# A change to a kernel

A Trainium2 kernel in raw Bass for eight cores. Each change is traced through the code before it is run; then its result is given, and at the end why.

## The inputs

From the reference program:

~~~python
kernel_name = 'mk_seq_preln_d1_jaxref_2048_846929'
def setup_inputs(seed: int = 0):
    np.random.seed(seed)
    _w = jnp.asarray
    def _L0_attn_setup():
        import jax, jax.numpy as jnp
        import numpy as np
        B, T, D, S = (4, 4096, 2048, 2048)
        EPS = 1e-05
        def _rmsnorm(x, w, eps):
            var = jnp.mean(jnp.square(x), axis=-1, keepdims=True)
            return x * jax.lax.rsqrt(var + eps) * w
        def _linear_scan(f, z):
            def step(h, fz):
                f_t, z_t = fz
                h = f_t * h + z_t
                return (h, h)
            h0 = jnp.zeros((f.shape[0], f.shape[2]), dtype=f.dtype)
            fT = jnp.swapaxes(f, 0, 1)
            zT = jnp.swapaxes(z, 0, 1)
            _, hs = jax.lax.scan(step, h0, (fT, zT))
            return jnp.swapaxes(hs, 0, 1)
        key = jax.random.key(seed)
        ks = jax.random.split(key, 10)
        sd = 1.0 / np.sqrt(D)
        ss = 1.0 / np.sqrt(S)
        return {'x': jax.random.normal(ks[0], (B, T, D), dtype=jnp.float32), 'rms_w': jnp.ones((D,), dtype=jnp.float32), 'Wf_w': jax.random.uniform(ks[1], (S, D), minval=-sd, maxval=sd, dtype=jnp.float32), 'Wf_b': jax.random.uniform(ks[2], (S,), minval=-sd, maxval=sd, dtype=jnp.float32), 'Wzg_w': jax.random.uniform(ks[3], (S, D), minval=-sd, maxval=sd, dtype=jnp.float32), 'Wz_w': jax.random.uniform(ks[4], (S, D), minval=-sd, maxval=sd, dtype=jnp.float32), 'Wga_w': jax.random.uniform(ks[5], (S, D), minval=-sd, maxval=sd, dtype=jnp.float32), 'Wgb_w': jax.random.uniform(ks[6], (S, D), minval=-sd, maxval=sd, dtype=jnp.float32), 'Wout_w': jax.random.uniform(ks[7], (D, S), minval=-ss, maxval=ss, dtype=jnp.float32), 'Wout_b': jax.random.uniform(ks[8], (D,), minval=-ss, maxval=ss, dtype=jnp.float32)}
    _L0_attn_in = _L0_attn_setup()
    def _L0_ffn_setup():
        import jax, jax.numpy as jnp
        import numpy as np
        TOPK = 2
        key = jax.random.key(seed)
        ks = jax.random.split(key, 6)
        B, T, H, S, r, ad = (2, 4096, 2048, 32, 16, 32)
        h = jax.random.normal(ks[0], (B, T, H), dtype=jnp.float32)
        Wr = jax.random.normal(ks[1], (S, H), dtype=jnp.float32) * 0.02
        U = jax.random.normal(ks[2], (S, H, r), dtype=jnp.float32) * 0.02
        V = jax.random.normal(ks[3], (S, r, H), dtype=jnp.float32) * 0.02
        attr = jax.random.normal(ks[4], (S, ad), dtype=jnp.float32) * 0.02
        Wa = jax.random.normal(ks[5], (1, ad), dtype=jnp.float32) * 0.02
        return {'h': h, 'Wr': Wr, 'U': U, 'V': V, 'attr': attr, 'Wa': Wa}
    _L0_ffn_in = _L0_ffn_setup()
    _d = {
        "L0_attn_x": _L0_attn_in["x"],
        "L0_attn_rms_w": _L0_attn_in["rms_w"],
        "L0_attn_Wf_w": _L0_attn_in["Wf_w"],
        "L0_attn_Wf_b": _L0_attn_in["Wf_b"],
        "L0_attn_Wzg_w": _L0_attn_in["Wzg_w"],
        "L0_attn_Wz_w": _L0_attn_in["Wz_w"],
        "L0_attn_Wga_w": _L0_attn_in["Wga_w"],
        "L0_attn_Wgb_w": _L0_attn_in["Wgb_w"],
        "L0_attn_Wout_w": _L0_attn_in["Wout_w"],
        "L0_attn_Wout_b": _L0_attn_in["Wout_b"],
        "L0_ffn_Wr": _L0_ffn_in["Wr"],
        "L0_ffn_U": _L0_ffn_in["U"],
        "L0_ffn_V": _L0_ffn_in["V"],
        "L0_ffn_attr": _L0_ffn_in["attr"],
        "L0_ffn_Wa": _L0_ffn_in["Wa"],
    }
    _x0 = _d["L0_attn_x"]
    _d["L0_attn_x"] = jax.random.normal(jax.random.fold_in(jax.random.key(seed), 1), (8, 2048, 2048), dtype=_x0.dtype)
    del _x0
    return _d
~~~

## The kernel

This version passes the check below. Parts that the changes do not touch are left out, as marked.

~~~python
import numpy as np
from contextlib import ExitStack
import concourse.bass as bass
import concourse.mybir as mybir
from concourse.bass_utils import run_bass_kernel_spmd
F32 = mybir.dt.float32
BF16 = mybir.dt.bfloat16
AF = mybir.ActivationFunctionType
ALU = mybir.AluOpType
AX = mybir.AxisListType
EPS = 1e-5
D = T = S = 2048
NE, R, AD = 32, 16, 32
KD = 16
NC = 16
NJ = 8
H = 512
GA, GB, ZG, Z, F = range(5)
A11, S3, A12, A22, S1, S2, S4 = range(7)
B11, T4, B21, B22, T1, T2, T3 = range(7)
BANK_A, BANK_D, BANK_B, BANK_C = range(4)
PRODUCTS = (("P1", A11, B11, BANK_A), ("P6", S2, T2, BANK_D), ("P7", S3, T3, BANK_B),
            ("P5", S1, T1, BANK_C), ("P2", A12, B21, BANK_A), ("P4", A22, T4, BANK_B),
            ("P3", S4, B22, BANK_C))
BANK_OF = {"11": BANK_A, "22": BANK_D, "21": BANK_B, "12": BANK_C}
STEPS = [(p, b, sc) for p, b in ((GA, 0), (GB, 0), (ZG, 0), (GA, 1), (GB, 1), (ZG, 1), (Z, 0), (Z, 1), (F, 0), (F, 1))
# ... lines 27 to 41 stand in the diff
    return 4 * ((g + 1) % 2)
def quarter(step):
    return str(step[1] + 1) + str(step[2] + 1)
def tr_bank(c):
    return 4 + 2 * (c % 2)
def dve_blocks(c):
    return 8 * (c % 2)
class Signal:
    def __init__(self, sem, known, step=1):
        self.sem, self.known, self.step = sem, known, step
        self.n = 0
        self.table = {}
    def mark(self, *key):
        self.n += self.step
        self.table[key] = self.n
        return self.step
    def at(self, *key):
        return self.known[key] if self.known else self.step
def build_program():
    return emit_program(emit_program({})[1])[0]
def emit_program(tables):
    nc = bass.Bass("TRN2", target_bir_lowering=False)
    x_h = nc.dram_tensor("x", [T, D], F32, kind="ExternalInput")
    wp_h = nc.dram_tensor("wp", [5 * NJ * 128, 4096], F32, kind="ExternalInput")
    wo_h = nc.dram_tensor("wo", [4 * 128, KD * 512], F32, kind="ExternalInput")
    u_h = nc.dram_tensor("u", [128, KD * 512], F32, kind="ExternalInput")
# ... lines 68 to 75 left out
    out_h = nc.dram_tensor("out", [T, D], F32, kind="ExternalOutput")
# ... lines 77 to 81 left out
    E = es.enter_context
    aop = E(nc.sbuf_tensor("aop", [128, 2 * 7 * 8 * H], BF16))
    wset = E(nc.sbuf_tensor("wset", [128, 3 * 7 * 1024], BF16))
    cu = E(nc.sbuf_tensor("cu", [128, 6 * H], F32))
# ... lines 86 to 88 left out
    fh = E(nc.sbuf_tensor("fh", [128, 4 * 1024], BF16))
    idbf = E(nc.sbuf_tensor("idbf", [128, 128], BF16))
    rmsw = E(nc.sbuf_tensor("rmsw_s", [128, KD], F32))
    wfb = E(nc.sbuf_tensor("wfb_s", [128, KD], F32))
    wr_sb = E(nc.sbuf_tensor("wr_sb", [128, KD * NE], BF16))
# ... lines 94 to 97 left out
    stats = E(nc.sbuf_tensor("stats", [128, 2 * 24], F32))
    lnp = E(nc.sbuf_tensor("lnp", [128, NC * 12], F32))
    l2 = E(nc.sbuf_tensor("l2", [128, 2 * 8], F32))
    rt = E(nc.sbuf_tensor("rt", [128, 2 * 16], F32))
    top8 = E(nc.sbuf_tensor("top8", [128, 2 * 8], F32))
    zap = E(nc.sbuf_tensor("zap", [128, 2 * NE], F32))
    msk = E(nc.sbuf_tensor("msk", [128, 2 * NE], F32))
    pexp = E(nc.sbuf_tensor("pexp", [128, 2 * NE], F32))
    g0 = E(nc.sbuf_tensor("g0", [128, 2 * NE], F32))
    junk = E(nc.sbuf_tensor("junk", [128, 2 * NE], F32))
    ps = [E(nc.psum_tensor(f"ps{i}", [128, 512], F32)) for i in range(8)]
# ... lines 109 to 127 left out
    u_sb = aop1[:, 8192:16384]
    v_sb = aop1[:, 16384:24576]
    h2t = [aop0[:, 24576:26624], aop0[:, 26624:28672]]
    x1 = [aop1[:, 24576:28672].bitcast(F32), cu[:, 0:2048], wset[:, 17408:21504].bitcast(F32),
# ... lines 132 to 134 left out
    h2 = [wset[:, 4096:6144], wset[:, 11264:13312]]
    gu = [wset[:, 6144:6656], wset[:, 6656:7168]]
    xin2 = [wset[:, 7168:11264].bitcast(F32), fh[:].bitcast(F32)]
    gut = [cu[:, 2048:2304].bitcast(BF16), cu[:, 2304:2560].bitcast(BF16)]
    psb = [p[:].bitcast(BF16) for p in ps]
    sc_ps = ps[7][:, 0:NE]
    gut_ps = psb[7][:, 512:1024]
# ... lines 142 to 153 left out
    uv_ld = [signal(f"uv_ld{n}", 16) for n in range(2)]
    b_ld = signal("b_ld", 16)
    g_ld = [signal(f"g_ld{b}", 16) for b in range(2)]
    x2_ld = [signal(f"x2_ld{b}", 16) for b in range(2)]
    out_st = [signal(f"out_st{b}", 16) for b in range(4)]
    pe_aw = signal("pe_aw")
    pe_tr = signal("pe_tr")
    pe_prod = signal("pe_prod")
    pe_wout = signal("pe_wout")
    pe_h2t = signal("pe_h2t")
    pe_route = signal("pe_route")
    pe_v = signal("pe_v")
# ... lines 166 to 172 left out
    act_ln2 = signal("act_ln2")
    act_route = signal("act_route")
# ... lines 175 to 179 left out
    dve_gate = signal("dve_gate")
    dve_x1 = signal("dve_x1")
    dve_ln2 = signal("dve_ln2")
    dve_route = signal("dve_route")
    dve_out = signal("dve_out")
# ... lines 185 to 189 left out
                e.wait_ge(pe_prod.sem, pe_prod.at(LAST[m - 3], "P3"))
# ... lines 191 to 196 left out
            e.wait_ge(act_ln.sem, act_ln.at("shift", c))
# ... lines 198 to 201 left out
        e.dma_start(out=idbf[:], in_=id_h[:, :]).then_inc(idbf_ld.sem, idbf_ld.mark("all"))
# ... lines 203 to 210 left out
                e.dma_start(out=wr_sb[:], in_=wr_h[:, :]).then_inc(wr_ld.sem, wr_ld.mark("all"))
# ... lines 212 to 218 left out
                e.dma_start(out=vb_h[:, :], in_=v_h[:, :]).then_inc(cast_st.sem, cast_st.mark("all"))
    def sync_program(e):
# ... lines 221 to 228 left out
        for j in range(NJ - 1):
            for i in range(2):
                for b in range(2):
                    e.wait_ge(dve_gate.sem, dve_gate.at(j, i, "gated", b))
# ... lines 233 to 235 left out
        for b in range(2):
            e.wait_ge(g_st[b].sem, g_st[b].at(NJ - 2))
        e.wait_ge(pe_prod.sem, pe_prod.at(LAST[NSET - 3], "P3"))
        load_g(e, 0)
        e.wait_ge(dve_gate.sem, dve_gate.at(NJ - 1, Z, 1, "12"))
        e.dma_start(out=bout, in_=woutb_h[:, :].to_broadcast([128, D])).then_inc(b_ld.sem, b_ld.mark("all"))
        e.wait_ge(pe_prod.sem, pe_prod.at(LAST[NSET - 2], "P3"))
        load_x2(e, 0)
        e.wait_ge(pe_prod.sem, pe_prod.at(NG - 1, "P3"))
        e.dma_start(out=wo_sb[3], in_=wob_h[384:512, :]).then_inc(wo_ld[3].sem, wo_ld[3].mark("all"))
        e.dma_start(out=u_sb, in_=ub_h[:, :]).then_inc(uv_ld[0].sem, uv_ld[0].mark("all"))
        e.wait_ge(dve_gate.sem, dve_gate.at(NJ - 1, 1, "gated", 1))
        load_x2(e, 1)
        load_g(e, 1)
        e.dma_start(out=v_sb, in_=vb_h[:, :]).then_inc(uv_ld[1].sem, uv_ld[1].mark("all"))
        for c in range(NC):
            if c + 2 < NC:
                e.wait_ge(dve_x1.sem, dve_x1.at(c, 3))
                load_x2(e, c + 2)
            if c % 2 == 1 and c // 2 + 2 < 8:
                e.wait_ge(pe_wout.sem, pe_wout.at(c, 3))
                if c == 3:
                    for b in range(2, 4):
                        e.wait_ge(g_st[b].sem, g_st[b].at(NJ - 2))
                load_g(e, c // 2 + 2)
# ... lines 261 to 267 stand in the diff
        e.dma_start(out=xin2[c % 2], in_=x_h[c * 128:(c + 1) * 128, :]
                    ).then_inc(x2_ld[c % 2].sem, x2_ld[c % 2].mark(c))
    def load_g(e, q):
        e.dma_start(out=gin[q % 2], in_=gs_h[q * 128:(q + 1) * 128, :]
                    ).then_inc(g_ld[q % 2].sem, g_ld[q % 2].mark(q))
    def store_out(e, c):
        e.wait_ge(dve_out.sem, dve_out.at(c, 3))
        e.dma_start(out=out_h[c * 128:(c + 1) * 128, :], in_=x1[c % 4]
                    ).then_inc(out_st[c % 4].sem, out_st[c % 4].mark(c))
    def wait_evac(e, c):
        if dve_blocks(c):
            e.wait_ge(dve_ev.sem, dve_ev.at(c))
        e.wait_ge(act_ev.sem, act_ev.at(c, KD - 1))
    def tensor_program(e):
        def transpose_x(c):
# ... lines 283 to 285 left out
            for k in range(KD):
                ins = e.transpose(psb[tr_bank(c) + k // 8][:, (k % 8) * 128:(k % 8 + 1) * 128],
                                  xn0[c % 3][:, k * 128:(k + 1) * 128], idbf[:])
            ins.then_inc(pe_tr.sem, pe_tr.mark(c))
        def step(h):
            p, b, sc = STEPS[h]
            if b == 0 and sc == 0:
# ... lines 293 to 295 left out
            elif h == 0:
                e.wait_ge(act_aw.sem, act_aw.at("all"))
            out = ps[step_bank(h)][:]
            for k in range(KD):
                ins = e.matmul(out, w_op(p, ((B11, T4), (B21, B22))[k // 8][sc])[:, (k % 8) * 128:(k % 8 + 1) * 128],
                               a_op(0, ((A11, A12), (S3, A22))[b][k // 8])[:, (k % 8) * H:(k % 8 + 1) * H],
                               start=(k == 0), stop=(k == KD - 1))
            ins.then_inc(pe_prod.sem, pe_prod.mark("step", p, b, sc))
        def product(g, name, op, wop, bank):
# ... lines 305 to 307 left out
            for kk in range(8):
                ins = e.matmul(out, w_op(m, wop)[:, kk * 128:(kk + 1) * 128],
# ... lines 310 to 324 left out
        e.wait_ge(const_ld.sem, const_ld.at("all"))
        e.matmul(ps[0][:, 0:NE], wat[:, :], attrt[:, :], start=True, stop=True
                 ).then_inc(pe_aw.sem, pe_aw.mark("all"))
        e.wait_ge(idbf_ld.sem, idbf_ld.at("all"))
# ... lines 329 to 337 left out
        for g in range(NG):
            j, p, i = GROUPS[g]
            m = SET_OF[g]
            for name, op, wop, bank in PRODUCTS:
                if name == "P1":
                    e.wait_ge(w_ld[m % 3].sem, w_ld[m % 3].at(m))
                    if g == 0:
                        wait_evac(e, NC - 2)
                        wait_evac(e, NC - 1)
                    bank_free(g, "11")
                elif name == "P6":
# ... lines 349 to 352 left out
                elif name == "P7":
# ... lines 354 to 357 left out
                elif name == "P5":
                    bank_free(g, "12")
                elif name == "P2":
                    e.wait_ge(act_c1.sem, act_c1.at(g))
                elif name == "P4":
                    e.wait_ge(dve_tsum.sem, dve_tsum.at(m, "T4"))
                    e.wait_ge(dve_u.sem, dve_u.at(g, "u3"))
                elif name == "P3":
                    if g in (0, 5):
                        e.wait_ge(dve_ssum.sem, dve_ssum.at(i, "S4"))
# ... lines 368 to 426 stand in the diff
            e.wait_ge(g_ld[(c // 2) % 2].sem, g_ld[(c // 2) % 2].at(c // 2))
        e.wait_ge(act_bias.sem, act_bias.at(c, n))
        gt = gin[(c // 2) % 2]
        for k in range(KD):
            if k == KD - 2 and n == 0 and c in (0, 8):
                e.wait_ge(dve_gate.sem, dve_gate.at(NJ - 1, c // 8, "gated", 1))
            if k < KD - 2:
                tokens = gt[:, k * 256 + (c % 2) * 128:k * 256 + (c % 2 + 1) * 128]
            else:
                tokens = state_of(og, c // 8, k - KD + 2)[:, (c % 8) * 128:(c % 8 + 1) * 128]
            ins = e.matmul(ps[n][:], tokens,
                           wo_sb[n][:, k * 512:(k + 1) * 512], start=False, stop=(k == KD - 1),
                           skip_group_check=True)
        ins.then_inc(pe_wout.sem, pe_wout.mark(c, n))
    def scalar_program(e):
        def scale_of(c):
            w = lnp[:, c * 12:(c + 1) * 12]
            e.wait_ge(dve_ln.sem, dve_ln.at("stat", c))
            e.activation(w[:, 4:6], w[:, 2:4], AF.Ln).then_inc(act_ln.sem, act_ln.mark("ln", c))
            e.wait_ge(act_ln.sem, act_ln.at("ln", c))
            e.activation(w[:, 6:8], w[:, 4:6], AF.Exp, scale=-0.5).then_inc(act_ln.sem, act_ln.mark("rs", c))
            e.wait_ge(act_ln.sem, act_ln.at("rs", c))
            e.activation(w[:, 9:11], w[:, 6:8], AF.Identity, scale=w[:, 11:12]
                         ).then_inc(act_ln.sem, act_ln.mark("shift", c))
        def evac_of(c):
            i, half, t0 = c // 8, (c // 4) % 2, (c % 4) * 128
            e.wait_ge(pe_tr.sem, pe_tr.at(c))
            for k in range(dve_blocks(c), KD):
                dst = a_op(i, (A11, A12, S3, A22)[2 * half + k // 8])
                e.activation(dst[:, (k % 8) * H + t0:(k % 8) * H + t0 + 128],
                             psb[tr_bank(c) + k // 8][:, (k % 8) * 128:(k % 8 + 1) * 128], AF.Identity,
                             scale=rmsw[:, k:k + 1]).then_inc(act_ev.sem, act_ev.mark(c, k))
        def bias_of(c, n):
            if c > 0:
                e.wait_ge(dve_x1.sem, dve_x1.at(c - 1, n))
            e.activation(ps[n][:], bout[:, n * 512:(n + 1) * 512], AF.Identity,
                         bias=lnp[:, c * 12 + 9:c * 12 + 10]).then_inc(act_bias.sem, act_bias.mark(c, n))
        def gate_of(j, p, i, q, bank):
            if p == F:
                blk = 2 * j + int(q[1]) - 1
                if (j, i) != (0, 0):
                    jp, ip = (j, 0) if i else (j - 1, 1)
                    e.wait_ge(dve_gate.sem, dve_gate.at(jp, ip, "scan", int(q[1]) - 1))
# ... lines 470 to 472 left out
            if p == ZG:
                e.wait_ge(dve_gate.sem, dve_gate.at(j, GB, i, q))
            elif j > 0:
                e.wait_ge(dve_gate.sem, dve_gate.at(j - 1, Z, i, q))
            elif i == 1:
                e.wait_ge(pe_tr.sem, pe_tr.at(NC - 1))
            e.activation(block_of(sg, i, q), bank[:], AF.Silu if p == GA else AF.Sigmoid
                         ).then_inc(act_gate.sem, act_gate.mark(j, p, i, q))
        def group_gate(g, q):
            if q == "11":
                e.wait_ge(pe_prod.sem, pe_prod.at(g, "P2"))
            else:
                e.wait_ge(dve_u.sem, dve_u.at(g, q))
            gate_of(*GROUPS[g], q, ps[base_of(g) + BANK_OF[q]])
        for dst, src in ((rmsw[:], rmsw_h), (wfb[:], wfb_h), (attrt[:], attrt_h), (wat[:], wat_h)):
            e.dma_start(out=dst, in_=src[:, :]).then_inc(const_ld.sem, const_ld.mark("all"))
        e.wait_ge(pe_aw.sem, pe_aw.at("all"))
        e.activation(awb[:], ps[0][:, 0:NE], AF.Sigmoid).then_inc(act_aw.sem, act_aw.mark("all"))
        e.wait_ge(const_ld.sem, const_ld.at("all"))
        e.activation(junk[:, 0:1], rmsw[:, 0:1], AF.Exp)
# ... lines 493 to 496 left out
        for h in range(NS):
            if 5 + h < NC:
                scale_of(5 + h)
            p, b, sc = STEPS[h]
            if p in (GA, ZG, F):
                e.wait_ge(pe_prod.sem, pe_prod.at("step", p, b, sc))
                gate_of(0, p, 0, quarter(STEPS[h]), ps[step_bank(h)])
            if 4 + h < NC:
                evac_of(4 + h)
        for g in range(NG):
            gates = GROUPS[g][1] in (GA, ZG, F)
            e.wait_ge(pe_prod.sem, pe_prod.at(g, "P1"))
# ... lines 509 to 567 stand in the diff
            st = stats[:, (c % 2) * 24:(c % 2 + 1) * 24]
            x = xin0[c % 6]
            e.wait_ge(x_ld[c % 6].sem, x_ld[c % 6].at(c))
            for q in range(4):
                e.bn_stats(st[:, 6 * q:6 * q + 6], x[:, q * 512:(q + 1) * 512]
                           ).then_inc(dve_ln.sem, dve_ln.mark("bns", c, q))
            e.wait_ge(dve_ln.sem, dve_ln.n)
            e.bn_aggr(w[:, 0:2], st).then_inc(dve_ln.sem, dve_ln.mark("aggr", c))
            e.wait_ge(dve_ln.sem, dve_ln.n)
            e.tensor_scalar(w[:, 3:4], w[:, 1:2], 1.0 + EPS, EPS * EPS, ALU.mult, ALU.add
                            ).then_inc(dve_ln.sem, dve_ln.mark("var", c))
            e.tensor_scalar_add(w[:, 2:3], w[:, 1:2], EPS).then_inc(dve_ln.sem, dve_ln.mark("var1", c))
            e.tensor_scalar_mul(w[:, 11:12], w[:, 0:1], -1.0).then_inc(dve_ln.sem, dve_ln.mark("stat", c))
        def evac_of(c):
# ... lines 582 to 586 left out
            e.tensor_tensor(dst, psb[tr_bank(c)].rearrange("p (k t) -> p k t", k=8),
                            rmsw[:, 0:8].rearrange("p (k o) -> p k o", o=1).to_broadcast([128, 8, 128]),
                            ALU.mult).then_inc(dve_ev.sem, dve_ev.mark(c))
        def s_sums_12(i):
            wait_evac(e, 8 * i + 6)
            wait_evac(e, 8 * i + 7)
            e.wait_ge(pool_xn.sem, pool_xn.at(NC - 1))
# ... lines 594 to 599 left out
        def s_sums_34(i):
            if i == 0:
                e.wait_ge(pe_prod.sem, pe_prod.at("step", F, 1, 1))
# ... lines 603 to 627 left out
        def group_gate(g, q):
            if q == "11":
                e.wait_ge(pe_prod.sem, pe_prod.at(g, "P2"))
            else:
                e.wait_ge(dve_u.sem, dve_u.at(g, q))
            gate_of(*GROUPS[g], q, ps[base_of(g) + BANK_OF[q]])
# ... lines 634 to 650 left out
                e.wait_ge(const_ld.sem, const_ld.at("all"))
            if c >= 2:
                evac_of(c - 1)
        for h in range(NS):
            if 5 + h < NC:
                stats_of(5 + h)
            p, b, sc = STEPS[h]
# ... lines 658 to 669 left out
        for g in range(NG):
# ... lines 671 to 676 left out
            e.wait_ge(pe_prod.sem, pe_prod.at(g, "P6"))
            e.wait_ge(act_c1.sem, act_c1.at(g))
            e.tensor_tensor(u2, bank_d[:], c1, ALU.add).then_inc(dve_u.sem, dve_u.mark(g, "u2"))
            e.wait_ge(pe_prod.sem, pe_prod.at(g, "P7"))
            e.wait_ge(dve_u.sem, dve_u.at(g, "u2"))
            e.tensor_tensor(u3, bank_b[:], u2, ALU.add).then_inc(dve_u.sem, dve_u.mark(g, "u3"))
            e.wait_ge(pe_prod.sem, pe_prod.at(g, "P5"))
            e.wait_ge(dve_u.sem, dve_u.at(g, "u3"))
            e.tensor_tensor(bank_d[:], bank_c[:], u3, ALU.add).then_inc(dve_u.sem, dve_u.mark(g, "22"))
            if after:
                scan(jp, ip, 1)
            if p in (GB, Z):
                group_gate(g, "22")
                group_gate(g, "11")
            if g in SUMS_IN:
                t_sums(SUMS_IN[g])
            e.wait_ge(pe_prod.sem, pe_prod.at(g, "P4"))
            e.tensor_tensor(bank_b[:], bank_b[:], u2, ALU.add).then_inc(dve_u.sem, dve_u.mark(g, "21"))
            if p in (GB, Z):
                group_gate(g, "21")
            if after:
                gated(jp, ip, 0)
            e.wait_ge(pe_prod.sem, pe_prod.at(g, "P3"))
            e.tensor_tensor(bank_c[:], bank_c[:], u2, ALU.add).then_inc(dve_u.sem, dve_u.mark(g, "12"))
            if p in (GB, Z):
                group_gate(g, "12")
            if after:
                gated(jp, ip, 1)
            if g == 2:
                s_sums_34(0)
            if p == F:
                scan(j, i, 0)
        lnp3 = lnp[:].rearrange("p (c w) -> p c w", w=12)
        e.tensor_scalar_add(lnp3[:, :, 8:9], lnp3[:, :, 6:7], 1.0).then_inc(dve_ln.sem, dve_ln.mark("one"))
        scan(NJ - 1, 1, 1)
# ... lines 712 to 742 stand in the diff
        e.wait_ge(dve_ln2.sem, dve_ln2.n)
        if c >= 2:
            e.wait_ge(act_ln2.sem, act_ln2.at("h2", c - 2))
        e.bn_aggr(w[:, 0:2], st).then_inc(dve_ln2.sem, dve_ln2.mark("aggr", c))
        e.wait_ge(dve_ln2.sem, dve_ln2.n)
        e.tensor_scalar_add(w[:, 2:3], w[:, 1:2], EPS).then_inc(dve_ln2.sem, dve_ln2.mark("var", c))
        e.tensor_scalar_mul(w[:, 6:7], w[:, 0:1], -1.0).then_inc(dve_ln2.sem, dve_ln2.mark("stat", c))
        e.wait_ge(act_ln2.sem, act_ln2.at("shift", c))
        if c >= 2:
            e.wait_ge(pe_h2t.sem, pe_h2t.at(c - 2))
        e.tensor_scalar(h2[c % 2][:, 1024:2048], x1[c % 4][:, 1024:2048], w[:, 4:5], w[:, 5:6],
                        ALU.mult, ALU.add).then_inc(dve_ln2.sem, dve_ln2.mark("h2", c))
    def h2t_half(e, c):
        e.wait_ge(pe_h2t.sem, pe_h2t.at(c))
        if c >= 2:
            e.wait_ge(pe_route.sem, pe_route.at(c - 2, "hu"))
        e.tensor_copy(h2t[c % 2][:, 0:1024], psb[4]).then_inc(dve_ln2.sem, dve_ln2.mark("h2t", c))
    def route_head(e, c):
        b = c % 2
        r = rt[:, b * 16:(b + 1) * 16]
        t8, zp, mk = top8[:, b * 8:(b + 1) * 8], zap[:, b * NE:(b + 1) * NE], msk[:, b * NE:(b + 1) * NE]
        e.wait_ge(pe_route.sem, pe_route.at(c, "sc"))
        e.max(out=t8, in_=sc_ps).then_inc(dve_route.sem, dve_route.mark(c, "max"))
        e.wait_ge(dve_route.sem, dve_route.n)
        e.tensor_scalar_mul(r[:, 0:1], t8[:, 0:1], -1.0).then_inc(dve_route.sem, dve_route.mark(c, "negm"))
        e.memset(t8[:, 2:8], -1e30).then_inc(dve_route.sem, dve_route.mark(c, "two"))
        e.wait_ge(dve_route.sem, dve_route.n)
        e.match_replace(out=zp, in_to_replace=t8, in_values=sc_ps, imm_value=-1e30
                        ).then_inc(dve_route.sem, dve_route.mark(c, "zap"))
        e.wait_ge(dve_route.sem, dve_route.n)
        e.tensor_tensor(mk, zp, sc_ps, ALU.not_equal).then_inc(dve_route.sem, dve_route.mark(c, "msk"))
    def route_tail(e, c):
        b = c % 2
        r = rt[:, b * 16:(b + 1) * 16]
        mk, px, gg, jk = (t[:, b * NE:(b + 1) * NE] for t in (msk, pexp, g0, junk))
        e.wait_ge(dve_route.sem, dve_route.n)
        e.wait_ge(act_route.sem, act_route.at(c, "exp"))
        e.scalar_tensor_tensor(gg, px, 1.0, mk, ALU.mult, ALU.mult, accum_out=r[:, 2:3]
                               ).then_inc(dve_route.sem, dve_route.mark(c, "g0"))
        e.wait_ge(dve_route.sem, dve_route.n)
        e.scalar_tensor_tensor(jk, gg, 1.0, awb[:], ALU.mult, ALU.mult, accum_out=r[:, 3:4]
                               ).then_inc(dve_route.sem, dve_route.mark(c, "gaw"))
        e.scalar_tensor_tensor(r[:, 4:5], r[:, 1:2], 1e-8, r[:, 2:3], ALU.mult, ALU.add
                               ).then_inc(dve_route.sem, dve_route.mark(c, "den"))
        e.wait_ge(dve_route.sem, dve_route.n)
        e.reciprocal(r[:, 5:6], r[:, 4:5]).then_inc(dve_route.sem, dve_route.mark(c, "rec"))
        e.wait_ge(dve_route.sem, dve_route.n)
        e.tensor_scalar(r[:, 6:7], r[:, 3:4], r[:, 5:6], 0.2, ALU.mult, ALU.mult
                        ).then_inc(dve_route.sem, dve_route.mark(c, "gate"))
        e.wait_ge(dve_route.sem, dve_route.n)
        e.tensor_scalar(r[:, 7:8], r[:, 6:7], 0.9, r[:, 5:6], ALU.add, ALU.mult
                        ).then_inc(dve_route.sem, dve_route.mark(c, "rf"))
        e.wait_ge(dve_route.sem, dve_route.n)
        e.wait_ge(pe_route.sem, pe_route.at(c, "hu"))
        if c >= 2:
            e.wait_ge(pe_route.sem, pe_route.at(c - 2, "gut"))
        e.scalar_tensor_tensor(gu[b].rearrange("p (e r) -> p e r", r=R),
                               ps[6][:].rearrange("p (e r) -> p e r", r=R), r[:, 7:8],
                               gg.rearrange("p (e o) -> p e o", o=1).to_broadcast([128, NE, R]),
                               ALU.mult, ALU.mult).then_inc(dve_route.sem, dve_route.mark(c, "gu"))
    def add_v(e, c):
# ... lines 804 to 810 stand in the diff
        block.scalar(scalar_program)
        block.sync(sync_program)
        block.tensor(tensor_program)
        block.vector(vector_program)
    return nc, {name: s.table for name, s in signals.items()}
def host_layouts(ins):
    order = ("Wga_w", "Wgb_w", "Wzg_w", "Wz_w", "Wf_w")
    f32 = lambda name: np.asarray(ins[name], dtype=np.float32)
    wp = np.empty((NJ, 5, 128, 2, 2, 8, 128), dtype=np.float32)
    for pr, name in enumerate(order):
        W = f32(f"L0_attn_{name}").reshape(NJ, 2, 128, 2, 8, 128)
        wp[:, pr] = W.transpose(0, 5, 3, 1, 4, 2)
    wp = wp.reshape(5 * NJ * 128, 4096)
    wo = np.ascontiguousarray(f32("L0_attn_Wout_w").reshape(4, 512, KD, 128).transpose(0, 3, 2, 1)
                              ).reshape(4 * 128, KD * 512)
    u = np.ascontiguousarray(f32("L0_ffn_U").transpose(1, 0, 2).reshape(KD, 128, NE * R).transpose(1, 0, 2)
                             ).reshape(128, KD * NE * R)
    v = np.ascontiguousarray(f32("L0_ffn_V").reshape(4, 128, D).transpose(1, 0, 2)).reshape(128, 4 * D)
    wr = np.ascontiguousarray(f32("L0_ffn_Wr").T.reshape(KD, 128, NE).transpose(1, 0, 2)).reshape(128, KD * NE)
    rmsw = np.ascontiguousarray(f32("L0_attn_rms_w").reshape(KD, 128).T)
    wfb = np.ascontiguousarray(f32("L0_attn_Wf_b").reshape(KD, 128).T)
    woutb = np.ascontiguousarray(f32("L0_attn_Wout_b").reshape(1, D))
# ... lines 833 to 850 left out
~~~

## The check

Each version is built for the chip and then run in the instruction-level simulator with its race detector on. The run must end, and the outputs must be finite and agree with the reference within bounds. A version can fail by a data race, a semaphore race, a deadlock, NaN or inf, wrong values, a read of memory that it has not written, or a refusal by the build. The simulator fills memory that was never written with NaN and refuses most reads of bytes that still belong to an earlier tile.

## Change 1, to the kernel above

~~~diff
--- before.py
+++ after.py
@@ -27,15 +27,17 @@
          for sc in range(2)]
 NS = len(STEPS)
 GROUPS = [(0, p, 1) for p in range(5)]
-GROUPS += [(j, p, i) for j in range(1, NJ) for p in range(5) for i in range(2)]
+GROUPS += [(j, p, i) for j in range(1, NJ)
+           for p, i in ((GA, 0), (GA, 1), (GB, 0), (GB, 1), (ZG, 0), (ZG, 1), (Z, 0), (F, 0), (Z, 1), (F, 1))]
 NG = len(GROUPS)
 WHEN = {key: g for g, key in enumerate(GROUPS)}
 SET_OF = [5 + g if j == 0 else 5 * j + 5 + p for g, (j, p, i) in enumerate(GROUPS)]
 NSET = SET_OF[-1] + 1
 FIRST = {m: SET_OF.index(m) for m in range(5, NSET)}
 LAST = {m: NG - 1 - SET_OF[::-1].index(m) for m in range(5, NSET)}
-SUMS_IN = {FIRST[m] - (1 if m <= 10 else 2): m for m in range(6, NSET)}
-V_BANK = (6, 4, 5, 6)
+SUMS_IN = {FIRST[m] - (1 if m <= 10 or m % 5 == F else 2): m for m in range(6, NSET)}
+def v_bank(c, n):
+    return n if c >= NC - 3 else (6, 4, 5, 6)[n]
 def step_bank(h):
     return 2 * ((h // 2) % 2) + h % 2
 def base_of(g):
@@ -261,7 +263,11 @@
             if c >= 2:
                 store_out(e, c - 2)
         store_out(e, NC - 2)
-        store_out(e, NC - 1)
+        for n in range(4):
+            e.wait_ge(dve_out.sem, dve_out.at(NC - 1, n))
+            e.dma_start(out=out_h[(NC - 1) * 128:NC * 128, n * 512:(n + 1) * 512],
+                        in_=x1[(NC - 1) % 4][:, n * 512:(n + 1) * 512]
+                        ).then_inc(out_st[(NC - 1) % 4].sem, out_st[(NC - 1) % 4].mark(NC - 1))
         for c in range(NC - 4, NC):
             e.wait_ge(out_st[c % 4].sem, out_st[c % 4].at(c))
     def load_x2(e, c):
@@ -368,59 +374,83 @@
                     e.wait_ge(dve_u.sem, dve_u.at(g, "22"))
                 product(g, name, op, wop, bank)
         e.wait_ge(wr_ld.sem, wr_ld.at("all"))
-        for c in range(NC + 2):
+        def transpose_gu(c):
+            e.wait_ge(dve_route.sem, dve_route.at(c, "gu"))
+            for k in range(4):
+                ins = e.transpose(gut_ps[:, k * 128:(k + 1) * 128], gu[c % 2][:, k * 128:(k + 1) * 128], idbf[:])
+            ins.then_inc(pe_route.sem, pe_route.mark(c, "gut"))
+        def v_of(c, ns):
+            e.wait_ge(act_route.sem, act_route.at(c, "gut"))
+            for n in ns:
+                if c == NC - 3:
+                    e.wait_ge(dve_x1.sem, dve_x1.at(NC - 1, n))
+                elif c > NC - 3:
+                    e.wait_ge(dve_out.sem, dve_out.at(c - 1, n))
+                elif n == 3:
+                    e.wait_ge(dve_out.sem, dve_out.at(c, 0))
+                for k in range(4):
+                    ins = e.matmul(ps[v_bank(c, n)][:], gut[c % 2][:, k * 128:(k + 1) * 128],
+                                   v_sb[:, k * D + n * 512:k * D + (n + 1) * 512],
+                                   start=(k == 0), stop=(k == 3))
+                ins.then_inc(pe_v.sem, pe_v.mark(c, n))
+        def transpose_h2(c, v):
+            e.wait_ge(act_ln2.sem, act_ln2.at("h2", c))
+            e.wait_ge(dve_ln2.sem, dve_ln2.at("h2", c))
+            if v >= 0:
+                e.wait_ge(dve_out.sem, dve_out.at(v, 1))
+            for k in range(KD):
+                if k == 8 and v >= 0:
+                    e.wait_ge(dve_out.sem, dve_out.at(v, 2))
+                ins = e.transpose(psb[4 + k // 8][:, (k % 8) * 128:(k % 8 + 1) * 128],
+                                  h2[c % 2][:, k * 128:(k + 1) * 128], idbf[:])
+            ins.then_inc(pe_h2t.sem, pe_h2t.mark(c))
+        def scores_and_u(c, v):
+            e.wait_ge(dve_ln2.sem, dve_ln2.at("h2t", c))
+            e.wait_ge(act_ln2.sem, act_ln2.at("h2t", c))
+            if v >= 0:
+                e.wait_ge(dve_out.sem, dve_out.at(v, 3))
+            ht = h2t[c % 2]
+            for k in range(KD):
+                ins = e.matmul(sc_ps, ht[:, k * 128:(k + 1) * 128], wr_sb[:, k * NE:(k + 1) * NE],
+                               start=(k == 0), stop=(k == KD - 1))
+            ins.then_inc(pe_route.sem, pe_route.mark(c, "sc"))
+            for k in range(KD):
+                ins = e.matmul(ps[6][:], ht[:, k * 128:(k + 1) * 128], u_sb[:, k * 512:(k + 1) * 512],
+                               start=(k == 0), stop=(k == KD - 1))
+            ins.then_inc(pe_route.sem, pe_route.mark(c, "hu"))
+        for c in range(NC - 1):
             wout(e, c, 0)
-            if 2 <= c:
-                e.wait_ge(dve_route.sem, dve_route.at(c - 2, "gu"))
-                for k in range(4):
-                    ins = e.transpose(gut_ps[:, k * 128:(k + 1) * 128],
-                                      gu[c % 2][:, k * 128:(k + 1) * 128], idbf[:])
-                ins.then_inc(pe_route.sem, pe_route.mark(c - 2, "gut"))
+            if c >= 2:
+                transpose_gu(c - 2)
             wout(e, c, 1)
-            if 2 <= c:
-                if c == 2:
-                    e.wait_ge(uv_ld[1].sem, uv_ld[1].at("all"))
-                e.wait_ge(act_route.sem, act_route.at(c - 2, "gut"))
-                for n in range(4):
-                    if n == 3:
-                        e.wait_ge(dve_out.sem, dve_out.at(c - 2, 0))
-                    for k in range(4):
-                        ins = e.matmul(ps[V_BANK[n]][:], gut[c % 2][:, k * 128:(k + 1) * 128],
-                                       v_sb[:, k * D + n * 512:k * D + (n + 1) * 512],
-                                       start=(k == 0), stop=(k == 3))
-                    ins.then_inc(pe_v.sem, pe_v.mark(c - 2, n))
-            if 1 <= c <= NC:
-                e.wait_ge(act_ln2.sem, act_ln2.at("h2", c - 1))
-                e.wait_ge(dve_ln2.sem, dve_ln2.at("h2", c - 1))
-                if c >= 2:
-                    e.wait_ge(dve_out.sem, dve_out.at(c - 2, 1))
-                for k in range(KD):
-                    if k == 8 and c >= 2:
-                        e.wait_ge(dve_out.sem, dve_out.at(c - 2, 2))
-                    ins = e.transpose(psb[4 + k // 8][:, (k % 8) * 128:(k % 8 + 1) * 128],
-                                      h2[(c - 1) % 2][:, k * 128:(k + 1) * 128], idbf[:])
-                ins.then_inc(pe_h2t.sem, pe_h2t.mark(c - 1))
+            if c == 2:
+                e.wait_ge(uv_ld[1].sem, uv_ld[1].at("all"))
+            if c >= 2:
+                v_of(c - 2, range(4))
+            if c >= 1:
+                transpose_h2(c - 1, c - 2)
             wout(e, c, 2)
-            if 1 <= c <= NC:
-                if c == 1:
-                    e.wait_ge(uv_ld[0].sem, uv_ld[0].at("all"))
-                e.wait_ge(dve_ln2.sem, dve_ln2.at("h2t", c - 1))
-                e.wait_ge(act_ln2.sem, act_ln2.at("h2t", c - 1))
-                if c >= 2:
-                    e.wait_ge(dve_out.sem, dve_out.at(c - 2, 3))
-                ht = h2t[(c - 1) % 2]
-                for k in range(KD):
-                    ins = e.matmul(sc_ps, ht[:, k * 128:(k + 1) * 128], wr_sb[:, k * NE:(k + 1) * NE],
-                                   start=(k == 0), stop=(k == KD - 1))
-                ins.then_inc(pe_route.sem, pe_route.mark(c - 1, "sc"))
-                for k in range(KD):
-                    ins = e.matmul(ps[6][:], ht[:, k * 128:(k + 1) * 128], u_sb[:, k * 512:(k + 1) * 512],
-                                   start=(k == 0), stop=(k == KD - 1))
-                ins.then_inc(pe_route.sem, pe_route.mark(c - 1, "hu"))
+            if c == 1:
+                e.wait_ge(uv_ld[0].sem, uv_ld[0].at("all"))
+            if c >= 1:
+                scores_and_u(c - 1, c - 2)
             wout(e, c, 3)
+        wout(e, NC - 1, 0)
+        transpose_gu(NC - 3)
+        wout(e, NC - 1, 1)
+        transpose_h2(NC - 2, NC - 4)
+        wout(e, NC - 1, 2)
+        wout(e, NC - 1, 3)
+        scores_and_u(NC - 2, NC - 4)
+        v_of(NC - 3, range(4))
+        transpose_h2(NC - 1, NC - 4)
+        transpose_gu(NC - 2)
+        scores_and_u(NC - 1, NC - 4)
+        v_of(NC - 2, range(3))
+        transpose_gu(NC - 1)
+        v_of(NC - 2, range(3, 4))
+        v_of(NC - 1, range(4))
     def wout(e, c, n):
-        if c >= NC:
-            return
         if c == 0:
             e.wait_ge(wo_ld[n].sem, wo_ld[n].at("all"))
         if c % 2 == 0 and n == 0:
@@ -509,59 +539,78 @@
             if g >= 2:
                 e.wait_ge(dve_u.sem, dve_u.at(g - 2, "u2"))
             e.activation(c_u(g, 0), ps[base_of(g) + BANK_A][:], AF.Identity).then_inc(act_c1.sem, act_c1.mark(g))
-            if g == NG - 1:
+            if g == NG - 2:
                 for n in range(3):
                     if n == 0:
                         e.wait_ge(cast_st.sem, cast_st.at("all"))
-                        e.wait_ge(pe_prod.sem, pe_prod.at(NG - 2, "P3"))
+                        e.wait_ge(pe_prod.sem, pe_prod.at(NG - 3, "P3"))
                     e.dma_start(out=wo_sb[n], in_=wob_h[n * 128:(n + 1) * 128, :]
                                 ).then_inc(wo_ld[n].sem, wo_ld[n].mark("all"))
             if gates:
-                for q in ("22", "11", "21", "12"):
-                    group_gate(g, q)
-            if g == NG - 1:
-                e.wait_ge(b_ld.sem, b_ld.at("all"))
-                for n in range(4):
-                    bias_of(0, n)
-        for c in range(NC + 2):
-            if 1 <= c <= NC:
-                w = l2[:, ((c - 1) % 2) * 8:((c - 1) % 2 + 1) * 8]
-                e.wait_ge(dve_ln2.sem, dve_ln2.at("stat", c - 1))
-                e.activation(w[:, 3:4], w[:, 2:3], AF.Ln).then_inc(act_ln2.sem, act_ln2.mark("ln", c - 1))
-                e.wait_ge(act_ln2.sem, act_ln2.at("ln", c - 1))
-                e.activation(w[:, 4:5], w[:, 3:4], AF.Exp, scale=-0.5
-                             ).then_inc(act_ln2.sem, act_ln2.mark("rs", c - 1))
-                e.wait_ge(act_ln2.sem, act_ln2.at("rs", c - 1))
-                e.activation(w[:, 5:6], w[:, 6:7], AF.Identity, scale=w[:, 4:5]
-                             ).then_inc(act_ln2.sem, act_ln2.mark("shift", c - 1))
-                e.wait_ge(act_ln2.sem, act_ln2.at("shift", c - 1))
-                if c >= 3:
-                    e.wait_ge(pe_h2t.sem, pe_h2t.at(c - 3))
-                e.activation(h2[(c - 1) % 2][:, 0:1024], x1[(c - 1) % 4][:, 0:1024], AF.Identity,
-                             bias=w[:, 5:6], scale=w[:, 4:5]).then_inc(act_ln2.sem, act_ln2.mark("h2", c - 1))
+                group_gate(g, "22")
+                group_gate(g, "11")
+                if g == NG - 1:
+                    e.wait_ge(b_ld.sem, b_ld.at("all"))
+                    for q in ("22", "11", "21", "12"):
+                        e.wait_ge(dve_gate.sem, dve_gate.at(NJ - 1, Z, 1, q))
+                    for n in range(4):
+                        bias_of(0, n)
+                group_gate(g, "21")
+                group_gate(g, "12")
+        def h2_of(c):
+            w = l2[:, (c % 2) * 8:(c % 2 + 1) * 8]
+            e.wait_ge(dve_ln2.sem, dve_ln2.at("stat", c))
+            e.activation(w[:, 3:4], w[:, 2:3], AF.Ln).then_inc(act_ln2.sem, act_ln2.mark("ln", c))
+            e.wait_ge(act_ln2.sem, act_ln2.at("ln", c))
+            e.activation(w[:, 4:5], w[:, 3:4], AF.Exp, scale=-0.5).then_inc(act_ln2.sem, act_ln2.mark("rs", c))
+            e.wait_ge(act_ln2.sem, act_ln2.at("rs", c))
+            e.activation(w[:, 5:6], w[:, 6:7], AF.Identity, scale=w[:, 4:5]
+                         ).then_inc(act_ln2.sem, act_ln2.mark("shift", c))
+            e.wait_ge(act_ln2.sem, act_ln2.at("shift", c))
             if c >= 2:
-                e.wait_ge(pe_route.sem, pe_route.at(c - 2, "gut"))
-                e.activation(gut[c % 2], gut_ps, AF.Identity
-                             ).then_inc(act_route.sem, act_route.mark(c - 2, "gut"))
-            if 1 <= c < NC:
+                e.wait_ge(pe_h2t.sem, pe_h2t.at(c - 2))
+            e.activation(h2[c % 2][:, 0:1024], x1[c % 4][:, 0:1024], AF.Identity,
+                         bias=w[:, 5:6], scale=w[:, 4:5]).then_inc(act_ln2.sem, act_ln2.mark("h2", c))
+        def gut_of(c):
+            e.wait_ge(pe_route.sem, pe_route.at(c, "gut"))
+            if c >= 2:
+                e.wait_ge(pe_v.sem, pe_v.at(c - 2, 3))
+            e.activation(gut[c % 2], gut_ps, AF.Identity).then_inc(act_route.sem, act_route.mark(c, "gut"))
+        def h2t_of(c):
+            e.wait_ge(pe_h2t.sem, pe_h2t.at(c))
+            if c >= 2:
+                e.wait_ge(pe_route.sem, pe_route.at(c - 2, "hu"))
+            e.activation(h2t[c % 2][:, 1024:2048], psb[5], AF.Identity
+                         ).then_inc(act_ln2.sem, act_ln2.mark("h2t", c))
+        def exp_of(c):
+            r = rt[:, (c % 2) * 16:(c % 2 + 1) * 16]
+            e.wait_ge(dve_route.sem, dve_route.at(c, "msk"))
+            e.activation(pexp[:, (c % 2) * NE:(c % 2 + 1) * NE], sc_ps, AF.Exp,
+                         bias=r[:, 0:1], accum_out=r[:, 1:2]).then_inc(act_route.sem, act_route.mark(c, "exp"))
+        for c in range(NC - 1):
+            if c >= 1:
+                h2_of(c - 1)
+            if c >= 2:
+                gut_of(c - 2)
+            if c >= 1:
                 bias_of(c, 3)
-            if c + 1 < NC:
-                bias_of(c + 1, 0)
-                bias_of(c + 1, 1)
-            if 1 <= c <= NC:
-                e.wait_ge(pe_h2t.sem, pe_h2t.at(c - 1))
-                if c >= 3:
-                    e.wait_ge(pe_route.sem, pe_route.at(c - 3, "hu"))
-                e.activation(h2t[(c - 1) % 2][:, 1024:2048], psb[5], AF.Identity
-                             ).then_inc(act_ln2.sem, act_ln2.mark("h2t", c - 1))
-            if c + 1 < NC:
-                bias_of(c + 1, 2)
-            if 1 <= c <= NC:
-                r = rt[:, ((c - 1) % 2) * 16:((c - 1) % 2 + 1) * 16]
-                e.wait_ge(dve_route.sem, dve_route.at(c - 1, "msk"))
-                e.activation(pexp[:, ((c - 1) % 2) * NE:((c - 1) % 2 + 1) * NE], sc_ps, AF.Exp,
-                             bias=r[:, 0:1], accum_out=r[:, 1:2]
-                             ).then_inc(act_route.sem, act_route.mark(c - 1, "exp"))
+            bias_of(c + 1, 0)
+            bias_of(c + 1, 1)
+            if c >= 1:
+                h2t_of(c - 1)
+            bias_of(c + 1, 2)
+            if c >= 1:
+                exp_of(c - 1)
+        h2_of(NC - 2)
+        gut_of(NC - 3)
+        bias_of(NC - 1, 3)
+        h2t_of(NC - 2)
+        h2_of(NC - 1)
+        exp_of(NC - 2)
+        h2t_of(NC - 1)
+        gut_of(NC - 2)
+        exp_of(NC - 1)
+        gut_of(NC - 1)
     def vector_program(e):
         def stats_of(c):
             w = lnp[:, c * 12:(c + 1) * 12]
@@ -712,31 +761,47 @@
         gated(NJ - 1, 1, 0)
         gated(NJ - 1, 1, 1)
         e.wait_ge(dve_ln.sem, dve_ln.at("one"))
-        for c in range(NC + 2):
-            for n in range(4):
-                if c < NC:
-                    cols = slice(n * 512, (n + 1) * 512)
-                    st = stats[:, (c % 2) * 24:(c % 2 + 1) * 24]
-                    if n == 0:
-                        e.wait_ge(x2_ld[c % 2].sem, x2_ld[c % 2].at(c))
-                        if c >= 4:
-                            e.wait_ge(out_st[c % 4].sem, out_st[c % 4].at(c - 4))
-                    e.wait_ge(pe_wout.sem, pe_wout.at(c, n))
-                    e.scalar_tensor_tensor(x1[c % 4][:, cols], xin2[c % 2][:, cols],
-                                           lnp[:, c * 12 + 8:c * 12 + 9], ps[n][:], ALU.mult, ALU.add
-                                           ).then_inc(dve_x1.sem, dve_x1.mark(c, n))
-                    e.wait_ge(dve_x1.sem, dve_x1.at(c, n))
-                    e.bn_stats(st[:, 6 * n:6 * n + 6], x1[c % 4][:, cols]
-                               ).then_inc(dve_ln2.sem, dve_ln2.mark("bns", c, n))
-                if n == 1 and c >= 2:
-                    add_v(e, c - 2)
-                if n == 1 and 1 <= c <= NC:
-                    h2t_half(e, c - 1)
-                if n == 2 and 1 <= c <= NC:
-                    route_head(e, c - 1)
-                    route_tail(e, c - 1)
-            if c < NC:
-                norm2(e, c)
+        def x1_of(c, n):
+            cols = slice(n * 512, (n + 1) * 512)
+            st = stats[:, (c % 2) * 24:(c % 2 + 1) * 24]
+            if n == 0:
+                e.wait_ge(x2_ld[c % 2].sem, x2_ld[c % 2].at(c))
+                if c >= 4:
+                    e.wait_ge(out_st[c % 4].sem, out_st[c % 4].at(c - 4))
+            e.wait_ge(pe_wout.sem, pe_wout.at(c, n))
+            e.scalar_tensor_tensor(x1[c % 4][:, cols], xin2[c % 2][:, cols],
+                                   lnp[:, c * 12 + 8:c * 12 + 9], ps[n][:], ALU.mult, ALU.add
+                                   ).then_inc(dve_x1.sem, dve_x1.mark(c, n))
+            e.wait_ge(dve_x1.sem, dve_x1.at(c, n))
+            e.bn_stats(st[:, 6 * n:6 * n + 6], x1[c % 4][:, cols]
+                       ).then_inc(dve_ln2.sem, dve_ln2.mark("bns", c, n))
+        for c in range(NC - 1):
+            x1_of(c, 0)
+            x1_of(c, 1)
+            if c >= 2:
+                add_v(e, c - 2)
+            if c >= 1:
+                h2t_half(e, c - 1)
+            x1_of(c, 2)
+            if c >= 1:
+                route_head(e, c - 1)
+                route_tail(e, c - 1)
+            x1_of(c, 3)
+            norm2(e, c)
+        x1_of(NC - 1, 0)
+        x1_of(NC - 1, 1)
+        h2t_half(e, NC - 2)
+        x1_of(NC - 1, 2)
+        x1_of(NC - 1, 3)
+        norm2(e, NC - 1)
+        route_head(e, NC - 2)
+        route_tail(e, NC - 2)
+        h2t_half(e, NC - 1)
+        add_v(e, NC - 3)
+        route_head(e, NC - 1)
+        route_tail(e, NC - 1)
+        add_v(e, NC - 2)
+        add_v(e, NC - 1)
     def norm2(e, c):
         st = stats[:, (c % 2) * 24:(c % 2 + 1) * 24]
         w = l2[:, (c % 2) * 8:(c % 2 + 1) * 8]
@@ -804,7 +869,7 @@
         for n in range(4):
             cols = slice(n * 512, (n + 1) * 512)
             e.wait_ge(pe_v.sem, pe_v.at(c, n))
-            e.tensor_tensor(x1[c % 4][:, cols], x1[c % 4][:, cols], ps[V_BANK[n]][:], ALU.add
+            e.tensor_tensor(x1[c % 4][:, cols], x1[c % 4][:, cols], ps[v_bank(c, n)][:], ALU.add
                             ).then_inc(dve_out.sem, dve_out.mark(c, n))
     with es, nc.Block() as block:
         block.gpsimd(pool_program)
~~~

### Trace

1. The hunks, in order.
- Constants: `GROUPS` now ends each j with (Z,0),(F,0),(Z,1),(F,1). `SUMS_IN` gains the F case. `V_BANK` becomes `v_bank(c, n)`, which uses banks 0-3 for c >= 13.
- Sync: the last store becomes four column pieces on `out_st[3]`.
- Tensor: the tail is unrolled after c = 14, and the helpers touch banks 0-7, `gut`, `h2`, `h2t`, `pe_route`, `pe_v` and `pe_h2t`.
- Scalar: the `wo_sb` loads move to `NG - 2`. `bias_of(0, n)` moves between the last F gates. The tail is unrolled, and `gut_of` gains a `pe_v` wait.
- Vector: the tail is unrolled, with `add_v` late.
- `add_v`: reads `ps[v_bank(c, n)]`.

2. Do the weight sets survive the new group order? Sets are m = 5j+5+p in slot m % 3. For j = 1, Z is set 13 (groups 11, 13) and F is set 14 (groups 12, 14). Set 15 takes the slot of set 12 (ZG), whose last group is 10. Set 16 waits for `LAST[13]` = 13 and set 17 for `LAST[14]` = 14. `LAST` rises with m, and `FIRST[m]` rises too and lies after `LAST[m - 3]`, so a loader that goes in set order cannot block itself.
`SUMS_IN` gives m = 11 to group 5, 12 to 7, 13 to 9, 14 to 11 and 15 to 13. The keys are distinct, and each lies before the first group of its set. No fault here.

3. Can the gate chain lock? `F` on the scalar engine waits for `"scan"` of the previous (j, i), and (j,0) still precedes (j,1). The vector engine's definition of `after` lies in left-out lines. Whether it keys on the previous group being F or on p == F, the scan of (j,0) precedes or accompanies the group that needs it. The printed lines show no cycle.

4. Early `wo_sb` loads: NG = 75. At g = 73 the wait is `pe_prod.at(NG - 3, "P3")`, which is (F,0), the last group with i = 0. The definition of `wo_sb` is left out. The event waited for is still P3 of (F,0), as the old `NG - 2` was, but set Z is now live for one more group. `h2t` starts at column 24576 of `aop0`, which is exactly three 8192-column blocks, so a placement in `aop0` fits. The printed lines show no overlap.

5. `bias_of(0, n)` writes banks 0-3 during g = 74. `base_of(74)` is 4, so the last group owns banks 4-7. Banks 0-3 belong to g = 73, (Z,1), which the vector engine reads. The loop `e.wait_ge(dve_gate.sem, dve_gate.at(NJ - 1, Z, 1, q))` over all four q closes it. The `b_ld` wait depends on the same Z gate "12", which does not wait for the scalar engine's g = 74 gates, so there is no cycle.

6. The four-piece store: `out_st[3]` gets 16 each for c = 3, 7, 11 and then 64. The vector wait for c = 15 asks for 48, before any piece is issued; the last wait asks for 112, the full total. As the Trainium skill's DMA page says, only the full count means that the data has landed, and 112 is that count. Closed.

7. Tail queues, written out.
- PE: wout(15,0), gu^T(13), wout(15,1), h2^T(14), wout(15,2), wout(15,3), scores/U(14), V(13), h2^T(15), gu^T(14), scores/U(15), V(14, 0-2), gu^T(15), V(14,3), V(15).
- ACT: h2(14), gut(13), bias(15,3), h2t(14), h2(15), exp(14), h2t(15), gut(14), exp(15), gut(15).
- DVE: x1(15,0-1), h2t(14), x1(15,2-3), norm2(15), route(14), h2t(15), add_v(13), route(15), add_v(14), add_v(15).

Deadlock walk: gut(13) needs gu^T(13), which needs route(13) from c = 14. h2t(14) needs h2^T(14). norm2(15) needs shift(15), which ACT issues after h2t(14). exp(14) needs msk(14), after scores(14). gu^T(14) needs gu(14). scores(15) needs both h2t(15) halves. V(14) needs gut(14) and `dve_out(13, n)`, and add_v(13) is queued before route(15). V(15) needs gut(15) and `dve_out(14, n)`. Every wait points to something already reachable, so no hang.

8. Banks 0-3 in the tail: V(13) waits for `dve_x1.at(NC - 1, n)`, the last read of `ps[n]`. V(14) and V(15) wait for `dve_out.at(c - 1, n)`. Banks 4-5: h2^T(15) follows scores(14), which waited for both h2t(14) copies. Bank 6: U(15) follows gu^T(14), which waited for gu(14), the reader of U(14). `gut[c % 2]` is covered by `pe_v.at(c - 2, 3)`. These close.

9. Bank 7 holds both `sc_ps = ps[7][:, 0:NE]` and `gut_ps = psb[7][:, 512:1024]`. Does each PE write there wait for the readers of the other half?
In the loop, at c = 8, ACT runs gut(6) before h2t(7). PE's scores(7) waits for `act_ln2.at("h2t", c)`, so the read of `gut_ps` by gut(6) is finished; ACT's queue is strict FIFO. For scores(14), gut(13) also precedes h2t(14) on ACT.

10. For scores(15) the ACT order is reversed: `h2t_of(NC - 1)` comes first, then `gut_of(NC - 2)`. PE issues `transpose_gu(NC - 2)` and then at once `scores_and_u(NC - 1, NC - 4)`. The waits in it are `dve_ln2` h2t(15), `act_ln2` h2t(15) and `dve_out.at(12, 3)`. None covers gut(14). The first wait for `act_route.at(14, "gut")` is in `v_of(NC - 2, range(3))`, after the scores.
So PE writes columns 0-31 of bank 7 while ACT may still read columns 256-511 of it, on all 128 partitions.

11. Does some indirect path order them? gut(14) waits for `pe_route.at(14, "gut")`, which PE raises just before scores(15); this orders only the read after the transposes. The vector engine is at add_v(13) or waiting for sc(15), and neither involves gut(14). ACT's exp(15) follows gut(14), but it is downstream of scores(15). No path exists.
The timing makes an overlap likely: gut(14) starts when gu^T(14) ends, and scores(15) can start then too. The skill's PSUM page states that two engines on one bank and quadrant collide even at disjoint columns, and that semaphores must guard by bank. The same gap leaves the vector engine's `e.max` on `sc_ps` of chunk 15 unordered with that ACT read.

12. gu^T(15) is ordered after gut(14): it waits for gu(15), which waited for exp(15), which follows gut(14) on ACT. The bytes of the two halves are disjoint, so a checker that went by bytes alone would see no fault.

13. Weighing: the group reorder, the moved biases, the split store and the tail waits hold on the printed lines. The one fault is bank 7 between scores(15) on PE and gut(14) on ACT, present on every schedule as a missing order. The forecast is a PSUM bank conflict reported by the race detector.

Verdict before the run: it fails with a data race (chance of passing: 22 in 100).

### Result

The version failed with a data race.

~~~text
PsumBankConflict: PSUM bank conflict (core 0): PE WRITE(ps7) and the earlier Activation READ(ps7) both use PSUM bank 7, partitions 0-31, and nothing orders them: the earlier instruction is Activation instruction #690 and engine PE is only synchronized with Activation instructions through #689.
Prior Instruction I-1702 : ACT Activation out=[dt.bfloat16@cu_set+4096:[[6144, 128], [1, 512]]] in=[dt.bfloat16@ps7_set+512:[[1024, 128], [1, 512]], 0, 1, 0] func=ActivationFunctionType.Identity  update:S[act_route]++1
Current Instruction I-9853 :  PE Matmult out=[dt.float32@ps7_set:[[512, 128], [1, 32]]] in=[dt.bfloat16@wr_sb_set:[[512, 128], [1, 32]], dt.bfloat16@aop_set+26624:[[57344, 128], [1, 128]]] start_tensor_calc=True stop_tensor_calc=False tile_size=(128, 128) tile_position=(0, 0) 
~~~

## Trying a fix

Step 10 found it. ACT #690 reads `ps7_set+512` into `cu_set+4096`: `gut_of(NC - 2)` filling `gut[0]`. PE I-9853 is the k = 0 score matmul of chunk 15, with `h2t[1]` at `aop_set+26624`. PE knows ACT through #689 only. A wait for `act_route` (14, "gut") must precede these scores.

~~~diff
--- before.py
+++ after.py
@@ -446,4 +446,5 @@
         transpose_h2(NC - 1, NC - 4)
         transpose_gu(NC - 2)
+        e.wait_ge(act_route.sem, act_route.at(NC - 2, "gut"))
         scores_and_u(NC - 1, NC - 4)
         v_of(NC - 2, range(3))
~~~

The wait puts the ACT read of `gut_ps` before the PE write of `sc_ps`, and `e.max` of chunk 15 follows through `pe_route`. No cycle arises: gut(14) needs gu^T(14) and V(12), both earlier on PE, and exp(14) and h2t(15) before it on ACT need only earlier work. Counts stay as they are. The other banks in the tail close on the printed lines. What remains is a hidden fault in left-out lines, such as the buffers touched by the group reorder. Chance of passing: 86 in 100.

The patched version passed the check.

The run confirms that the fault is gone from the simulator; the patched version was not run on a chip. The wait cures the fault and gives up no permitted overlap, since the bank rule bars scores(15) from running beside that read. "must precede" is too narrow: `gut_of(NC - 2)` placed before `h2t_of(NC - 1)` would order it too. The `act_route` wait in `v_of(NC - 2, range(3))` becomes redundant.

## Why change 1 failed

The deciding rule, from the PSUM page of the Trainium skill and from the message, is that order is needed per bank and quadrant, so disjoint columns do not help.

The first kernel ran V(14), with its `act_route` wait, before scores(15).

On a chip an overlap raises `PSUM_COLLISION` and corrupts the read, by the PSUM page. Whether the two overlap in time there was not run.

The trace in hindsight. Steps 9 to 11 decided it: in the loop the `h2t` wait covers the earlier `gut` read by the scalar engine's order, and the tail reverses that order. The numbers recounted hold: 75 groups, bases 4 and 0 for groups 74 and 73, `out_st` at 48 and then 112, and columns 256-511.

The second exposure in step 11, `e.max` against the same scalar read, is closed in the patched version too: scores(15) there follows gut(14), and `e.max` waits for those scores.

Step 4 rests on the unprinted `wo_sb`, and step 3 on the unprinted `after` and scan lines. The patch adds only a wait before scores(15), so its pass settles both within the simulator, along with the moved biases in step 5. It also bears out the walk for a hang in step 7, whose queues the patch leaves in place.

To carry over. When a software-pipelined tail is unrolled and the order on one engine changes, recheck each PSUM bank that holds two tiles: a wait on one copy covers the other tile's read only while that read is ordered before the copy, by coming earlier on the same engine or by a wait.
